# A change to a kernel

A Trainium2 kernel in raw Bass. Each change is traced through the code before it is run; then its result is given, and at the end why.

## The inputs

From the reference program:

~~~python
kernel_name = 'mk_prb_d1_jaxref_r8_bd8a87'
~~~

The reference program's inputs, by name, type and shape:

~~~text
L0_attn_x: float32 [8, 512, 128]
L0_attn_W1q: float32 [128, 128]
L0_attn_b1q: float32 [128]
L0_attn_W2q: float32 [128, 128]
L0_attn_b2q: float32 [128]
L0_attn_W1k: float32 [128, 128]
L0_attn_b1k: float32 [128]
L0_attn_W2k: float32 [128, 128]
L0_attn_b2k: float32 [128]
L0_attn_W1v: float32 [128, 128]
L0_attn_b1v: float32 [128]
L0_attn_W2v: float32 [128, 128]
L0_attn_b2v: float32 [128]
L0_attn_ln_w: float32 [128]
L0_attn_ln_b: float32 [128]
L0_ffn_Ws1: float32 [128, 512]
L0_ffn_bs1: float32 [512]
L0_ffn_Ws2: float32 [256, 128]
L0_ffn_bs2: float32 [128]
L0_ffn_We1: float32 [12, 128, 768]
L0_ffn_be1: float32 [12, 768]
L0_ffn_We2: float32 [12, 384, 128]
L0_ffn_be2: float32 [12, 128]
L0_ffn_Wr: float32 [128, 12]
L0_ffn_br: float32 [12]
~~~

## The kernel

This version passes the check below. Parts that the changes do not touch are left out, as marked.

~~~python
import concourse.bass as bass
from concourse import mybir
from contextlib import ExitStack
P = 128
BATCH, SEQ, D = 8, 512, 128
TOKENS = BATCH * SEQ
TPB = SEQ // P
TILES = TOKENS // P
E, TOP = 12, 2
HS, HR = 2 * D, 3 * D
CS, CR = HS // P, HR // P
SLOTS = 256
SUB = SLOTS // P
EXPERT_TILES = (TOP * TOKENS + E * (SLOTS - 1)) // SLOTS
ALL_SLOTS = EXPERT_TILES * SLOTS
SUBTILES = ALL_SLOTS // P
EPS = 1e-5
INV_SCALE = 1.0 / float(128 * 256) ** 0.5
INV_TAU = 1.0 / 1.5
MASKED = -3.0e38
ASSIGN = TOP * TILES
ET = E * TILES
PAIRS = BATCH // 2
E_PAIRS = EXPERT_TILES // 2
CHUNK = 16
INV_STEPS = ASSIGN // CHUNK
RING = 2
WEIGHT_RING = 4
E_TURNS = (EXPERT_TILES - 2) // WEIGHT_RING
C_ID = 0
C_MASK = C_ID + P
C_BEFORE = C_MASK + SEQ
C_REV = C_BEFORE + P
C_TILE = C_REV + ET
C_IOTA = C_TILE + EXPERT_TILES * E
C_TOKEN = C_IOTA + P
C_ALL = C_TOKEN + ASSIGN
B_1 = 0
B_2 = 3
B_S1 = 5
B_ALL = B_S1 + 2 * CS
R_BR = 0
R_B2V = R_BR + E
R_LNW = R_B2V + D
R_LNB = R_LNW + D
R_BS2 = R_LNB + D
R_ALL = R_BS2 + D
W1_ALL = 2 * HR + 2 * CR
W2_ALL = CR * D + D
def block_kernel(nc, x, w1, w2, ws1, ws2, expert1, expert2, wr, consts, bias_cols, bias_rows, out):
    fp32, fp32r, fp16 = mybir.dt.float32, mybir.dt.float32r, mybir.dt.float16
    i32, u32 = mybir.dt.int32, mybir.dt.uint32
    ALU, ACT, AX = mybir.AluOpType, mybir.ActivationFunctionType, mybir.AxisListType
    ds = bass.ds
    x_tiled = x.rearrange("b (t p) d -> p (b t) d", p=P)
    out_tiled = out.rearrange("b (t p) d -> p (b t) d", p=P)
    xn_rows = nc.dram_tensor("xn_rows", [TOKENS, D], fp32, kind="Internal").ap()
    slot_y = nc.dram_tensor("slot_y", [ALL_SLOTS, D], fp32, kind="Internal").ap()
# ... lines 59 to 63 left out
    with ctx:
        def sb(name, shape, dt=fp32):
            return ctx.enter_context(nc.sbuf_tensor(name, shape, dt))
        def sem(name):
            return ctx.enter_context(nc.semaphore(name))
        def sems(*names):
            return [sem(n) for n in names]
# ... lines 71 to 73 left out
        kT_all = sb("kT_all", [P, TOKENS])
        v_all = sb("v_all", [P, TILES, D])
        acc = sb("acc", [P, TILES, D])
        on_all = x_all
# ... lines 78 to 85 left out
        bcol = sb("bcol", [P, B_ALL])
# ... lines 87 to 95 left out
        half_neg = sb("half_neg", [P, TILES])
# ... lines 97 to 106 left out
        first = sb("first", [P, TILES])
# ... lines 108 to 112 left out
        slot = sb("slot", [P, TOP, TILES], u32)
# ... lines 114 to 117 left out
        weight = sb("weight", [P, TOP, TILES])
        h_sb = sb("h_sb", [P, 2, SEQ])
        kT_st = h_sb
        gate_sb = sb("gate_sb", [P, 2, SEQ])
# ... lines 122 to 136 left out
        e2_sb = [xnT_st[:, 0, :], xnT_st[:, 1, :], spare[:, 0:W2_ALL], spare[:, W2_ALL:2 * W2_ALL]]
        idx_st = sb("idx_st", [P, 2, SUB], u32)
        xs_sb = xn_st[:, :, 0:SUB, :]
        xsT_hi, xsT_lo = sb("xsT_hi", [P, 2, SLOTS], fp32r), sb("xsT_lo", [P, 2, SLOTS], fp32r)
        egate = gate_sb[:, :, 0:SLOTS]
        ys_sb = h_sb[:, 0, :].rearrange("p (u s d) -> p u s d", u=2, d=D)
        o_stats = sb("o_stats", [P, 2 * TPB, 6])
        o_mean, o_rstd, o_shift, o_var_eps, o_diff = (sb(n, [P, 2 * TPB]) for n in ("o_mean", "o_rstd", "o_shift", "o_var_eps", "o_diff"))
        y_st = scratch[:, 0:2 * TOP * SEQ].rearrange("p (u k t d) -> p u k t d", u=2, k=TOP, d=D)
        yidx_st = sb("yidx_st", [P, 2, TOP, TPB], u32)
        bank = [ctx.enter_context(nc.psum_tensor(f"bank{i}", [P, 512], fp32)) for i in range(8)]
        const_in, bias_in, w_in = sems("const_in", "bias_in", "w_in")
        x_in = [sem(f"x_in{q}") for q in range(4)]
        set_up, cast, w_high, w_low = sems("set_up", "cast", "w_high", "w_low")
        a_stat, a_step, a_var, a_rstd, a_shift = sems("a_stat", "a_step", "a_var", "a_rstd", "a_shift")
        a_xn, a_xn_act, a_tr, a_st, a_hi, a_lo, a_lg = sems("a_xn", "a_xn_act", "a_tr", "a_st", "a_hi", "a_lo", "a_lg")
        a_keep = sems("a_keep0", "a_keep1")
        b_h, b_gelu, b_o, b_evac = sems("b_h", "b_gelu", "b_o", "b_evac")
        r_step, r_taken, r_rank, r_slot, r_split, r_owner, r_gap, r_exp = sems(
            "r_step", "r_taken", "r_rank", "r_slot", "r_split", "r_owner", "r_gap", "r_exp")
        i_st, i_high, i_mm, i_done, i_map = sems("i_st", "i_high", "i_mm", "i_done", "i_map")
        e_x, e_st = (sems(f"{n}0", f"{n}1") for n in ("e_x", "e_st"))
        e_w1, e_w2 = ([sem(f"{n}{k}") for k in range(WEIGHT_RING)] for n in ("e_w1", "e_w2"))
        e_idx, e_tr, e_xhi, e_xlo, e_whi, e_wlo = sems("e_idx", "e_tr", "e_xhi", "e_xlo", "e_whi", "e_wlo")
        e_g, e_a, e_gate, e_act, e_y, e_yev = sems("e_g", "e_a", "e_gate", "e_act", "e_y", "e_yev")
        e_side, wait_holder = sems("e_side", "wait_holder")
        c_k, c_s, c_mask, c_o, c_stat, c_step, c_var, c_rstd, c_shift, c_on = sems(
            "c_k", "c_s", "c_mask", "c_o", "c_stat", "c_step", "c_var", "c_rstd", "c_shift", "c_on")
        d_g, d_a, d_gate, d_act, d_y, d_acc = sems("d_g", "d_a", "d_gate", "d_act", "d_y", "d_acc")
        gathered = sems("gathered0", "gathered1")
        f_idx, f_weight, f_w, f_res, f_scaled, f_y0, f_done, stored = sems(
            "f_idx", "f_weight", "f_w", "f_res", "f_scaled", "f_y0", "f_done", "stored")
        B_ITEMS, D_ITEMS = 3 * BATCH, CS * BATCH
        def expert_tile(i, n):
            return WEIGHT_RING * i + n, n % WEIGHT_RING, i + n // WEIGHT_RING, WEIGHT_RING // 2 * i + n // 2
        SIDE_PAIRS = TILES // 2
        QT = TILES // 4
        HALF = TILES // 2
        block = ctx.enter_context(nc.Block())
        @block.sync
        def _(sp):
# ... lines 178 to 183 left out
            sp.dma_start(brow[:, :], bias_rows).then_inc(bias_in, 16)
            sp.dma_start(bcol[:, :], bias_cols).then_inc(bias_in, 16)
            for n in range(3):
                sp.dma_start(w1_sb[:, n * D:(n + 1) * D], w1[n]).then_inc(w_in, 16)
# ... lines 188 to 190 left out
            with sp.Fori(0, PAIRS) as i:
                for u in range(2):
                    b = 2 * i + u
                    sp.wait_ge(a_xn, b + 1 + RING)
                    sp.sem_inc(wait_holder, 1)
                    sp.wait_ge(a_xn_act, b + 1)
                    sp.wait_ge(a_keep[u], 16 * i + 16)
                    sp.dma_start(xn_tiled[:, ds(b * TPB, TPB), :], xn_st[:, u, :, :]).then_inc(a_keep[u], 16)
            def owner_rows(j):
                return ds(sp.value_load(owner[0:1, ds(j, 1)], min_val=0, max_val=E - 1) * P, P)
            def load_first(t):
                j, k, _, _ = t
                rows = owner_rows(j)
                if not (isinstance(j, int) and j < WEIGHT_RING):
                    sp.wait_ge(e_wlo, CR * (j - 1))
                    sp.sem_inc(wait_holder, 1)
                sp.dma_start(e1_sb[k], expert1_rows[rows, :]).then_inc(e_w1[k], 16)
            def load_second(t):
                j, k, _, _ = t
                rows = owner_rows(j)
                if not (isinstance(j, int) and j < WEIGHT_RING):
                    sp.wait_ge(e_yev, j - 1)
                    sp.sem_inc(wait_holder, 1)
                sp.dma_start(e2_sb[k], expert2_rows[rows, :]).then_inc(e_w2[k], 16)
            def store(t):
                j, k, _, _ = t
                sp.wait_ge(e_yev, j + 1 + RING)
                sp.dma_start(slot_y_tiled[:, ds(j * SUB, SUB), :], ys_sb[:, k % 2, :, :]).then_inc(e_st[k % 2], 16)
            sp.wait_ge(r_owner, 1)
            for n in range(2):
                load_first(expert_tile(0, n))
            sp.wait_ge(a_lo, BATCH + RING)
            for n in range(2):
                load_second(expert_tile(0, n))
# ... lines 225 to 228 left out
            TURNS = (EXPERT_TILES - WEIGHT_RING) // WEIGHT_RING
            with sp.Fori(0, TURNS) as i:
                for n in range(WEIGHT_RING):
                    load_first(expert_tile(i, n + WEIGHT_RING))
                    store(expert_tile(i, n))
                    load_second(expert_tile(i, n + WEIGHT_RING))
            for n in range(WEIGHT_RING * TURNS, EXPERT_TILES):
                if n + WEIGHT_RING < EXPERT_TILES:
                    load_first(expert_tile(0, n + WEIGHT_RING))
                    load_second(expert_tile(0, n + WEIGHT_RING))
                store(expert_tile(0, n))
            with sp.Fori(0, BATCH) as b:
                sp.wait_ge(f_done, b + 1 + RING)
                sp.dma_start(out_tiled[:, ds(b * TPB, TPB), :], acc[:, ds(b * TPB, TPB), :]).then_inc(stored, 16)
            sp.wait_ge(stored, 16 * BATCH)
        @block.gpsimd
        def _(pool):
            pool.sem_inc(a_lo, RING)
            nc.gpsimd.memset(half_neg[:, :], -0.5).then_inc(set_up, 1)
            nc.gpsimd.memset(ones16[:, :], 1.0).then_inc(set_up, 1)
            nc.gpsimd.memset(zeros16[:, :], 0.0).then_inc(set_up, 1)
            nc.gpsimd.memset(ones_et[:, :], 1.0).then_inc(set_up, 1)
            pool.wait_ge(set_up, 4)
            for h in range(2):
                at = slice(h * HALF, (h + 1) * HALF)
                pool.wait_ge(a_var, h + 1)
                nc.gpsimd.tensor_tensor(x_rstd[:, at], var_eps[:, at], half_neg[:, at], ALU.pow).then_inc(a_rstd, 1)
            with pool.Fori(0, PAIRS) as i:
                for u in range(2):
                    b = 2 * i + u
                    pool.wait_ge(a_hi, b + 1 + RING)
                    nc.gpsimd.tensor_tensor(xT_lo[:, ds(b * SEQ, SEQ)], xnT_st[:, u, :],
                                            xT_hi[:, ds(b * SEQ, SEQ)].bitcast(fp32), ALU.subtract).then_inc(a_lo, 1)
            pool.wait_ge(w_high, 2)
            nc.gpsimd.tensor_tensor(w1_lo[:, :], w1_sb[:, :], w1_hi[:, :].bitcast(fp32), ALU.subtract).then_inc(w_low, 1)
            nc.gpsimd.tensor_tensor(ws1_lo[:, :], ws1_sb[:, :], ws1_hi[:, :].bitcast(fp32), ALU.subtract).then_inc(w_low, 1)
            def gather_rows(j, u):
                pool.wait_ge(e_tr, j + 1)
                nc.gpsimd.tensor_copy(idx_st[:, u, :], slot_token[:, ds(j * SUB, SUB)]).then_inc(e_idx, 1)
                pool.wait_ge(e_idx, j + 1)
                pool.sem_inc(wait_holder, 1)
                for s in range(SUB):
                    nc.gpsimd.indirect_dma_start(xs_sb[:, u, s, :], None, xn_rows,
                                                 bass.IndirectOffsetOnAxis(ap=idx_st[:, u, s:s + 1], axis=0)).then_inc(e_x[u], 16)
            def prepare(i):
                at = ds(2 * i, 2)
                nc.gpsimd.tensor_tensor(acc[:, at, :], x_all[:, at, :], lnb_bs2[:, :].unsqueeze(1).to_broadcast([P, 2, D]),
                                        ALU.add).then_inc(e_side, 1)
                nc.gpsimd.tensor_tensor(v_all[:, at, :], v_all[:, at, :],
                                        brow[:, R_B2V:R_B2V + D].unsqueeze(1).to_broadcast([P, 2, D]), ALU.add).then_inc(e_side, 1)
            pool.wait_ge(i_map, 1)
            for u in range(2):
                pool.wait_ge(a_keep[u], 16 * PAIRS + 16)
            pool.wait_ge(b_evac, B_ITEMS + RING)
            with pool.Fori(0, SIDE_PAIRS) as i:
                for u in range(2):
                    gather_rows(2 * i + u, u)
                prepare(i)
            with pool.Fori(SIDE_PAIRS, E_PAIRS) as i:
                for u in range(2):
                    gather_rows(2 * i + u, u)
            gather_rows(EXPERT_TILES - 1, 0)
            def gather_back(b, u):
                pool.wait_ge(f_done, b + 1)
                nc.gpsimd.tensor_copy(yidx_st[:, u, :, :], slot[:, :, ds(b * TPB, TPB)]).then_inc(f_idx, 1)
                pool.wait_ge(f_idx, b + 1)
                pool.sem_inc(wait_holder, 1)
                for k in range(TOP):
                    for t in range(TPB):
                        nc.gpsimd.indirect_dma_start(y_st[:, u, k, t, :], None, slot_y,
                                                     bass.IndirectOffsetOnAxis(ap=yidx_st[:, u, k, t:t + 1], axis=0)
                                                     ).then_inc(gathered[u], 16)
            pool.wait_ge(e_st[0], 16 * (EXPERT_TILES - E_PAIRS) + 16)
            pool.wait_ge(e_st[1], 16 * E_PAIRS + 16)
            with pool.Fori(0, PAIRS) as i:
                gather_back(2 * i, 0)
                pool.wait_ge(c_var, i + 1)
                nc.gpsimd.tensor_tensor(o_rstd[:, :], o_var_eps[:, :], half_neg[:, 0:2 * TPB], ALU.pow).then_inc(c_rstd, 1)
                gather_back(2 * i + 1, 1)
        @block.scalar
        def _(act):
            for s in (a_st, a_hi, b_gelu, b_evac, e_xhi, e_gate, c_on, d_gate):
                act.sem_inc(s, RING)
            for h in range(2):
                act.wait_ge(a_shift, h + 1)
                with act.Fori(h * PAIRS // 2, (h + 1) * PAIRS // 2) as i:
                    for u in range(2):
                        b = 2 * i + u
# ... lines 317 to 319 left out
                        nc.scalar.activation(xn_st[:, u, TPB - 1, :], x_all[:, ds(t, 1), :].rearrange("p a d -> p (a d)"), ACT.Identity,
                                             bias=x_shift[:, ds(t, 1)], scale=x_rstd[:, ds(t, 1)]).then_inc(a_xn_act, 1)
                    for u in range(2):
                        b = 2 * i + u
                        act.wait_ge(a_tr, b + 1 + RING)
                        act.wait_ge(a_lg, b + 1)
                        act.wait_ge(a_lo, b + 1)
                        nc.scalar.activation(xnT_st[:, u, :], bank[4 + u][:, :], ACT.Copy).then_inc(a_st, 1)
                        nc.scalar.activation(xT_hi[:, ds(b * SEQ, SEQ)], bank[4 + u][:, :], ACT.Copy).then_inc(a_hi, 1)
            act.wait_ge(w_in, 16 * 8)
            nc.scalar.activation(w1_hi[:, :], w1_sb[:, :], ACT.Copy).then_inc(w_high, 1)
            nc.scalar.activation(ws1_hi[:, :], ws1_sb[:, :], ACT.Copy).then_inc(w_high, 1)
            act.wait_ge(bias_in, 48)
            nc.scalar.mul(qbias[:, :], bcol[:, B_2:B_2 + 1], INV_SCALE).then_inc(w_high, 1)
            act.wait_ge(w_high, 3)
            def gelu(m, n, h):
                act.wait_ge(b_h, m + 1)
                act.wait_ge(b_o, m + 1)
                nc.scalar.activation(h_sb[:, h, :], bank[h][:, :], ACT.Gelu, bias=bcol[:, B_1 + n:B_1 + n + 1]).then_inc(b_gelu, 1)
            def evac(m, b, n, h):
                act.wait_ge(b_o, m + 1 + RING)
                if n == 0:
                    nc.scalar.activation(qT_all[:, ds(b * SEQ, SEQ)], bank[2 + h][:, :], ACT.Identity,
                                         bias=qbias[:, :], scale=INV_SCALE).then_inc(b_evac, 1)
                elif n == 1:
                    nc.scalar.activation(kT_all[:, ds(b * SEQ, SEQ)], bank[2 + h][:, :], ACT.Identity,
                                         bias=bcol[:, B_2 + 1:B_2 + 2]).then_inc(b_evac, 1)
                else:
                    nc.scalar.activation(v_all[:, ds(b * TPB, TPB), :],
                                         bank[2 + h][:, :].rearrange("p (t d) -> p t d", d=D), ACT.Copy).then_inc(b_evac, 1)
            def qkv_pair(i):
                for k in range(6):
                    gelu(6 * i + k, k % 3, k % 2)
                    if k:
                        evac(6 * i + k - 1, 2 * i + (k - 1) // 3, (k - 1) % 3, (k - 1) % 2)
                evac(6 * i + 5, 2 * i + 1, 2, 1)
# ... lines 356 to 361 left out
            def weight_high(t, c):
                j, k, use, _ = t
                if c == 0:
                    act.wait_ge(e_w1[k], 16 * use + 16)
                at = slice(c * 2 * P, (c + 1) * 2 * P)
                nc.scalar.activation(e1_hi[:, k % 2, at], e1_sb[k][:, at], ACT.Copy).then_inc(e_whi, 1)
            def rows_high(t):
                j, u = t[0], t[1] % 2
                act.wait_ge(e_tr, j + 1 + RING)
                nc.scalar.activation(xsT_hi[:, u, :], bank[2 + u][:, 0:SLOTS], ACT.Copy).then_inc(e_xhi, 1)
            def expert_gates(t, after):
                j, u = t[0], t[1] % 2
                for c in range(CR):
                    m = CR * j + c
                    g = (CR * u + c) % 2
                    act.wait_ge(e_g, m + 1)
                    act.wait_ge(e_act, m + 1)
                    nc.scalar.activation(egate[:, g, :], bank[4 + g][:, 0:SLOTS], ACT.Gelu,
                                         bias=eb1[:, u, CR + c:CR + c + 1]).then_inc(e_gate, 1)
                    if after:
                        if c == 1:
                            rows_high(after)
                        weight_high(after, c)
            for c in range(CR):
                weight_high(expert_tile(0, 0), c)
            rows_high(expert_tile(0, 0))
            expert_gates(expert_tile(0, 0), expert_tile(0, 1))
            with act.Fori(0, E_TURNS) as i:
                for n in range(1, 1 + WEIGHT_RING):
                    expert_gates(expert_tile(i, n), expert_tile(i, n + 1))
            for n in range(1 + WEIGHT_RING * E_TURNS, EXPERT_TILES):
                expert_gates(expert_tile(0, n), expert_tile(0, n + 1) if n + 1 < EXPERT_TILES else None)
            def y_scale(b, u):
                act.wait_ge(gathered[u], 16 * TOP * TPB * (b // 2 + 1) if isinstance(b, int) else 16 * TOP * TPB * (turn[0] + 1))
                for k in range(TOP):
                    for t in range(TPB):
                        last = nc.scalar.activation(y_st[:, u, k, t, :], y_st[:, u, k, t, :], ACT.Copy,
                                                    scale=weight[:, k, ds(b * TPB + t, 1)])
                last.then_inc(f_scaled, 1)
            turn = [None]
            act.wait_ge(f_weight, 1)
            act.wait_ge(e_st[0], 16 * (EXPERT_TILES - E_PAIRS) + 16)
            act.wait_ge(e_st[1], 16 * E_PAIRS + 16)
            act.wait_ge(e_side, 2 * SIDE_PAIRS)
            with act.Fori(0, PAIRS) as i:
                turn[0] = i
                for u in range(2):
                    b = 2 * i + u
                    act.wait_ge(c_o, b + 1)
                    nc.scalar.activation(kT_st[:, u, :], kT_all[:, ds(b * SEQ, SEQ)], ACT.Copy).then_inc(c_k, 1)
                for k in range(2 * CS):
                    m = 2 * CS * i + k
                    c = k % CS
                    act.wait_ge(d_g, m + 1)
                    act.wait_ge(d_act, m + 1)
                    nc.scalar.activation(gate_sb[:, k % 2, :], bank[4 + k % 2][:, :], ACT.Gelu,
                                         bias=bcol[:, B_S1 + CS + c:B_S1 + CS + c + 1]).then_inc(d_gate, 1)
                    if k == 0:
                        act.wait_ge(c_shift, i + 1)
                        for u in range(2):
                            for t in range(TPB):
                                s = u * TPB + t
                                last = nc.scalar.activation(on_all[:, ds((2 * i + u) * TPB + t, 1), :].rearrange("p a d -> p (a d)"),
                                                            bank[u][:, t * D:(t + 1) * D], ACT.Identity,
                                                            bias=o_shift[:, s:s + 1], scale=o_rstd[:, s:s + 1])
                            last.then_inc(c_on, 1)
                y_scale(2 * i, 0)
                y_scale(2 * i + 1, 1)
        @block.vector
        def _(dve):
            steps = [0]
            def step(ins):
                steps[0] += 1
                ins.then_inc(r_step, 1)
                dve.wait_ge(r_step, steps[0])
            def moments(stats, mean, var, dif, counter, base, made):
                even, odd = stats[:, :, 1], stats[:, :, 4]
                nc.vector.tensor_tensor(mean, even, odd, ALU.add).then_inc(counter, 1)
                nc.vector.tensor_tensor(dif, even, odd, ALU.subtract).then_inc(counter, 1)
                nc.vector.tensor_tensor(var, stats[:, :, 2], stats[:, :, 5], ALU.add).then_inc(counter, 1)
                dve.wait_ge(counter, base + 3)
                nc.vector.tensor_tensor(dif, dif, dif, ALU.mult).then_inc(counter, 1)
                nc.vector.tensor_scalar(var, var, 1.0 / D, EPS, ALU.mult, ALU.add).then_inc(counter, 1)
                nc.vector.tensor_scalar(mean, mean, 0.5, None, ALU.mult).then_inc(counter, 1)
                dve.wait_ge(counter, base + 6)
                nc.vector.scalar_tensor_tensor(var, dif, 0.25, var, ALU.mult, ALU.add).then_inc(made, 1)
            for s in (a_xn, e_act, e_xlo, e_yev, c_mask, d_act, d_acc, f_done):
                dve.sem_inc(s, RING)
            dve.sem_inc(e_wlo, RING * CR)
            for h in range(2):
                for q in (2 * h, 2 * h + 1):
                    dve.wait_ge(x_in[q], 16)
                    with dve.Fori(q * QT // 2, (q + 1) * QT // 2) as t:
                        for s in range(2):
                            last = nc.vector.bn_stats(x_stats[:, ds(2 * t + s, 1), :].rearrange("p a d -> p (a d)"),
                                                      x_all[:, ds(2 * t + s, 1), :].rearrange("p a d -> p (a d)"))
                        last.then_inc(a_stat, 1)
                dve.wait_ge(a_stat, (h + 1) * HALF // 2)
                at = slice(h * HALF, (h + 1) * HALF)
                moments(x_stats[:, at, :], x_mean[:, at], var_eps[:, at], diff[:, at], a_step, 6 * h, a_var)
            for h in range(2):
                at = slice(h * HALF, (h + 1) * HALF)
                dve.wait_ge(a_rstd, h + 1)
                nc.vector.scalar_tensor_tensor(x_shift[:, at], x_mean[:, at], -1.0, x_rstd[:, at], ALU.mult, ALU.mult).then_inc(a_shift, 1)
                with dve.Fori(h * PAIRS // 2, (h + 1) * PAIRS // 2) as i:
                    for u in range(2):
# ... lines 468 to 470 left out
                        for t in range(TPB - 1):
                            last = nc.vector.tensor_scalar(xn_st[:, u, t, :],
                                                           x_all[:, ds(b * TPB + t, 1), :].rearrange("p a d -> p (a d)"),
                                                           x_mean[:, ds(b * TPB + t, 1)], x_rstd[:, ds(b * TPB + t, 1)],
                                                           ALU.subtract, ALU.mult)
                        last.then_inc(a_xn, 1)
            dve.wait_ge(const_in, 16)
            dve.wait_ge(bias_in, 48)
            nc.vector.tensor_copy(before16[:, :], cst[:, C_BEFORE:C_BEFORE + P]).then_inc(cast, 1)
            nc.vector.tensor_copy(iota16[:, :], cst[:, C_IOTA:C_IOTA + P]).then_inc(cast, 1)
            nc.vector.tensor_tensor(lnb_bs2[:, :], brow[:, R_LNB:R_LNB + D], brow[:, R_BS2:R_BS2 + D], ALU.add).then_inc(cast, 1)
            def et(ap):
                return ap.rearrange("p (e t) -> p e t", t=TILES)
            def te(ap):
                return ap.rearrange("p (e t) -> p t e", t=TILES)
            def over_e(ap):
                return ap.unsqueeze(1).to_broadcast([P, E, TILES])
            def over_t(ap):
                return ap.unsqueeze(2).to_broadcast([P, E, TILES])
# ... lines 490 to 557 left out
            def weight_low(t, c):
                j, k, use, _ = t
                if c == 0:
                    dve.wait_ge(e_w1[k], 16 * use + 16)
                    nc.vector.tensor_copy(eb1[:, k % 2, :], e1_sb[k][:, 2 * HR:W1_ALL])
                dve.wait_ge(e_whi, CR * j + c + 1)
                at = slice(c * 2 * P, (c + 1) * 2 * P)
                nc.vector.tensor_tensor(e1_lo[:, k % 2, at], e1_sb[k][:, at], e1_hi[:, k % 2, at].bitcast(fp32),
                                        ALU.subtract).then_inc(e_wlo, 1)
            def rows_low(t):
                j, u = t[0], t[1] % 2
                dve.wait_ge(e_xhi, j + 1 + RING)
                nc.vector.tensor_tensor(xsT_lo[:, u, :], bank[2 + u][:, 0:SLOTS], xsT_hi[:, u, :].bitcast(fp32),
                                        ALU.subtract).then_inc(e_xlo, 1)
# ... lines 572 to 586 left out
            def expert_rows(t):
                j, k, _, pair = t
                u = k % 2
                dve.wait_ge(e_y, j + 1 + RING)
                dve.wait_ge(e_st[u], 16 * pair + 16)
                for s in range(SUB):
                    last = nc.vector.tensor_tensor(ys_sb[:, u, s, :], bank[u][:, s * D:(s + 1) * D], e2_sb[k][:, CR * D:W2_ALL], ALU.add)
                last.then_inc(e_yev, 1)
# ... lines 595 to 606 left out
            def scores_out(i, k):
                u, j = k // TPB, k % TPB
                w = SEQ - j * P
                dve.wait_ge(c_s, 2 * TPB * i + k + 1)
                nc.vector.tensor_tensor(sT[:, u, j, 0:w], bank[2 + k % 2][:, 0:w], mask[:, 0:w], ALU.mult).then_inc(c_mask, 1)
            def row_stats(b, u):
                dve.wait_ge(c_o, b + 1 + RING)
                for t in range(TPB):
                    last = nc.vector.bn_stats(o_stats[:, u * TPB + t, :], bank[u][:, t * D:(t + 1) * D])
                last.then_inc(c_stat, 1)
            def shared_act(i, k):
                m = 2 * CS * i + k
                c = k % CS
                dve.wait_ge(d_a, m + 1)
                dve.wait_ge(d_gate, m + 1 + RING)
                if c == 0:
                    dve.wait_ge(d_y, 2 * i + k // CS + 1)
                nc.vector.scalar_tensor_tensor(act_sb[:, k // CS, c, :], bank[6 + k % 2][:, :], bcol[:, B_S1 + c:B_S1 + c + 1],
                                               gate_sb[:, k % 2, :], ALU.add, ALU.mult).then_inc(d_act, 1)
            def add_attention(b):
                at = ds(b * TPB, TPB)
                dve.wait_ge(c_on, b + 1 + RING)
                nc.vector.tensor_tensor(on_all[:, at, :], on_all[:, at, :],
                                        brow[:, R_LNW:R_LNW + D].unsqueeze(1).to_broadcast([P, TPB, D]), ALU.mult).then_inc(f_w, 1)
                dve.wait_ge(f_w, b + 1)
                nc.vector.tensor_tensor(acc[:, at, :], acc[:, at, :], on_all[:, at, :], ALU.add).then_inc(f_res, 1)
            def add_shared(b, u):
                at = ds(b * TPB, TPB)
                dve.wait_ge(d_y, b + 1 + RING)
                dve.wait_ge(f_res, b + 1)
                nc.vector.tensor_tensor(acc[:, at, :], acc[:, at, :], bank[2 + u][:, :].rearrange("p (t d) -> p t d", d=D),
                                        ALU.add).then_inc(d_acc, 1)
            def add_experts(b, u):
                at = ds(b * TPB, TPB)
                dve.wait_ge(f_scaled, b + 1)
                dve.wait_ge(d_acc, b + 1 + RING)
                nc.vector.tensor_tensor(acc[:, at, :], acc[:, at, :], y_st[:, u, 0, :, :], ALU.add).then_inc(f_y0, 1)
                dve.wait_ge(f_y0, b + 1)
                nc.vector.tensor_tensor(acc[:, at, :], acc[:, at, :], y_st[:, u, 1, :, :], ALU.add).then_inc(f_done, 1)
            dve.wait_ge(e_side, 2 * SIDE_PAIRS)
            with dve.Fori(0, PAIRS) as i:
                for k in range(TPB + 2):
                    scores_out(i, k)
                row_stats(2 * i, 0)
                for k in range(TPB + 2, 2 * TPB):
                    scores_out(i, k)
                row_stats(2 * i + 1, 1)
                dve.wait_ge(c_stat, 2 * i + 2)
                moments(o_stats[:, :, :], o_mean[:, :], o_var_eps[:, :], o_diff[:, :], c_step, 6 * i, c_var)
                shared_act(i, 0)
                dve.wait_ge(c_rstd, i + 1)
                nc.vector.scalar_tensor_tensor(o_shift[:, :], o_mean[:, :], -1.0, o_rstd[:, :], ALU.mult, ALU.mult).then_inc(c_shift, 1)
                for k in range(1, CS + 1):
                    shared_act(i, k)
                add_attention(2 * i)
                add_attention(2 * i + 1)
                for k in range(CS + 1, 2 * CS):
                    shared_act(i, k)
                for u in range(2):
                    add_shared(2 * i + u, u)
                for u in range(2):
                    add_experts(2 * i + u, u)
        @block.tensor
        def _(pe):
            mm = nc.tensor.matmul
            for s in (a_tr, a_lg, b_o, i_mm, e_tr, e_y, c_o, d_y):
                pe.sem_inc(s, RING)
            def split_mm(dst, w_high, w_low, x_high, x_low):
                mm(dst, w_high, x_high, start=True, stop=False)
                mm(dst, w_high, x_low, start=False, stop=False)
                return mm(dst, w_low, x_high, start=False, stop=True)
            pe.wait_ge(const_in, 16)
            pe.wait_ge(bias_in, 48)
            with pe.Fori(0, PAIRS) as i:
                for u in range(2):
                    b = 2 * i + u
                    pe.wait_ge(a_xn, b + 1 + RING)
                    pe.wait_ge(a_xn_act, b + 1)
                    pe.wait_ge(a_hi, b + 1)
                    for t in range(TPB):
                        last = nc.tensor.transpose(bank[4 + u][:, t * P:(t + 1) * P], xn_st[:, u, t, :], ident)
                    last.then_inc(a_tr, 1)
                for u in range(2):
                    b = 2 * i + u
                    pe.wait_ge(a_st, b + 1 + RING)
                    for t in range(TPB):
                        last = mm(bank[6][:, ds((b * TPB + t) * E, E)], xnT_st[:, u, t * P:(t + 1) * P], wr_sb[:, :],
                                  start=True, stop=True)
                    last.then_inc(a_lg, 1)
            def hidden(m, b, n, h):
                pe.wait_ge(b_gelu, m + 1)
                split_mm(bank[h][:, :], w1_hi[:, n * D:(n + 1) * D], w1_lo[:, n * D:(n + 1) * D],
                         xT_hi[:, ds(b * SEQ, SEQ)], xT_lo[:, ds(b * SEQ, SEQ)]).then_inc(b_h, 1)
            def second(m, n, h):
                pe.wait_ge(b_gelu, m + 1 + RING)
                pe.wait_ge(b_evac, m + 1)
                if n < 2:
                    mm(bank[2 + h][:, :], w2_sb[:, n, :], h_sb[:, h, :], start=True, stop=True).then_inc(b_o, 1)
                else:
                    for t in range(TPB):
                        last = mm(bank[2 + h][:, t * D:(t + 1) * D], h_sb[:, h, t * P:(t + 1) * P], w2_sb[:, n, :],
                                  start=True, stop=True)
                    last.then_inc(b_o, 1)
            def qkv_pair(i):
                for k in range(6):
                    hidden(6 * i + k, 2 * i + k // 3, k % 3, k % 2)
                    if k:
                        second(6 * i + k - 1, (k - 1) % 3, (k - 1) % 2)
                second(6 * i + 5, 2, 1)
# ... lines 716 to 733 left out
            def slot_transposes(t):
                j, k, _, pair = t
                u = k % 2
                pe.wait_ge(e_x[u], 16 * SUB * pair + 16 * SUB)
                pe.wait_ge(e_xlo, j + 1)
                for s in range(SUB):
                    last = nc.tensor.transpose(bank[2 + u][:, s * P:(s + 1) * P], xs_sb[:, u, s, :], ident)
                last.then_inc(e_tr, 1)
# ... lines 742 to 754 left out
            def expert_down(t, c):
                j, k, use, _ = t
                u = k % 2
                if c == 0:
                    pe.wait_ge(e_w2[k], 16 * use + 16)
                    pe.wait_ge(e_yev, j + 1)
                pe.wait_ge(e_act, CR * j + c + 1 + RING)
                for s in range(SUB):
                    last = mm(bank[u][:, s * D:(s + 1) * D], eact[:, u, c, s * P:(s + 1) * P], e2_sb[k][:, c * D:(c + 1) * D],
                              start=(c == 0 and s == 0), stop=(c == CR - 1 and s == SUB - 1))
                if c == CR - 1:
                    last.then_inc(e_y, 1)
            def expert(t, before, after):
                for c in range(CR):
                    expert_up(t, c)
                    if c == 1 and after:
                        slot_transposes(after)
                    if before:
                        expert_down(before, c)
# ... lines 774 to 777 left out
            with pe.Fori(0, E_TURNS) as i:
                for n in range(1, 1 + WEIGHT_RING):
                    expert(expert_tile(i, n), expert_tile(i, n - 1), expert_tile(i, n + 1))
            for n in range(1 + WEIGHT_RING * E_TURNS, EXPERT_TILES):
                expert(expert_tile(0, n), expert_tile(0, n - 1), expert_tile(0, n + 1) if n + 1 < EXPERT_TILES else None)
            for c in range(CR):
                expert_down(expert_tile(0, EXPERT_TILES - 1), c)
            def scores(i, k):
                u, j = k // TPB, k % TPB
                b = 2 * i + u
                if j == 0:
                    pe.wait_ge(c_k, b + 1)
                pe.wait_ge(c_mask, 2 * TPB * i + k + 1)
                mm(bank[2 + k % 2][:, 0:SEQ - j * P], kT_st[:, u, j * P:(j + 1) * P],
                   qT_all[:, ds(b * SEQ + j * P, SEQ - j * P)], start=True, stop=True).then_inc(c_s, 1)
            def attend(i, u):
                b = 2 * i + u
                pe.wait_ge(c_mask, 2 * TPB * i + TPB * (u + 1) + RING)
                pe.wait_ge(c_on, b + 1)
                for t in range(TPB):
                    for j in range(t + 1):
                        last = mm(bank[u][:, t * D:(t + 1) * D], sT[:, u, j, (t - j) * P:(t - j + 1) * P],
                                  v_all[:, ds(b * TPB + j, 1), :].rearrange("p a d -> p (a d)"), start=(j == 0), stop=(j == t))
                last.then_inc(c_o, 1)
            def shared_up(i, k):
                m = 2 * CS * i + k
                c = k % CS
                at = ds((2 * i + k // CS) * SEQ, SEQ)
                pe.wait_ge(d_gate, m + 1)
                cols = slice(HS + c * P, HS + (c + 1) * P)
                split_mm(bank[4 + k % 2][:, :], ws1_hi[:, cols], ws1_lo[:, cols], xT_hi[:, at], xT_lo[:, at]).then_inc(d_g, 1)
                pe.wait_ge(d_act, m + 1)
                cols = slice(c * P, (c + 1) * P)
                split_mm(bank[6 + k % 2][:, :], ws1_hi[:, cols], ws1_lo[:, cols], xT_hi[:, at], xT_lo[:, at]).then_inc(d_a, 1)
            def shared_down(i, u):
                pe.wait_ge(d_act, 2 * CS * i + CS * (u + 1) + RING)
                pe.wait_ge(c_mask, 2 * TPB * (i + 1) + RING)
                for t in range(TPB):
                    for c in range(CS):
                        last = mm(bank[2 + u][:, t * D:(t + 1) * D], act_sb[:, u, c, t * P:(t + 1) * P], ws2_sb[:, c, :],
                                  start=(c == 0), stop=(c == CS - 1))
                last.then_inc(d_y, 1)
            pe.wait_ge(e_yev, EXPERT_TILES + RING)
            pe.wait_ge(e_side, 2 * SIDE_PAIRS)
            with pe.Fori(0, PAIRS) as i:
                pe.wait_ge(d_acc, 2 * i + RING)
                for k in range(TPB + 2):
                    scores(i, k)
                attend(i, 0)
                for k in range(TPB + 2, 2 * TPB):
                    scores(i, k)
                attend(i, 1)
                for k in range(CS + 1):
                    shared_up(i, k)
                shared_down(i, 0)
# ... lines 833 to 835 left out
def kernel(**inputs):
# ... lines 837 to 839 left out
    def a(name):
        return np.ascontiguousarray(inputs["L0_" + name])
# ... lines 842 to 850 left out
    c[:, C_TOKEN:C_ALL] = np.tile(np.arange(TILES), TOP)[None, :] * P + row - TOKENS // 2
# ... lines 852 to 865 left out
    args = [nc.dram_tensor(f"in_{n}", v.shape, mybir.dt.from_np(v.dtype), kind="ExternalInput").ap() for n, v in arrays.items()]
    out = nc.dram_tensor("out_0", (BATCH, SEQ, D), mybir.dt.float32, kind="ExternalOutput").ap()
# ... lines 868 to 871 left out
~~~

## The check

Each version is built for the chip and then run in the instruction-level simulator with its race detector on. The run must end, and the outputs must be finite and agree with the reference within bounds. A version can fail by a data race, a semaphore race, a deadlock, NaN or inf, wrong values, a read of memory that it has not written, or a refusal by the build. The simulator fills memory that was never written with NaN and refuses most reads of bytes that still belong to an earlier tile.

## Change 1, to the kernel above

~~~diff
--- before.py
+++ after.py
@@ -143,7 +143,6 @@
         o_stats = sb("o_stats", [P, 2 * TPB, 6])
         o_mean, o_rstd, o_shift, o_var_eps, o_diff = (sb(n, [P, 2 * TPB]) for n in ("o_mean", "o_rstd", "o_shift", "o_var_eps", "o_diff"))
         y_st = scratch[:, 0:2 * TOP * SEQ].rearrange("p (u k t d) -> p u k t d", u=2, k=TOP, d=D)
-        yidx_st = sb("yidx_st", [P, 2, TOP, TPB], u32)
         bank = [ctx.enter_context(nc.psum_tensor(f"bank{i}", [P, 512], fp32)) for i in range(8)]
         const_in, bias_in, w_in = sems("const_in", "bias_in", "w_in")
         x_in = [sem(f"x_in{q}") for q in range(4)]
@@ -163,9 +162,9 @@
         c_k, c_s, c_mask, c_o, c_stat, c_step, c_var, c_rstd, c_shift, c_on = sems(
             "c_k", "c_s", "c_mask", "c_o", "c_stat", "c_step", "c_var", "c_rstd", "c_shift", "c_on")
         d_g, d_a, d_gate, d_act, d_y, d_acc = sems("d_g", "d_a", "d_gate", "d_act", "d_y", "d_acc")
-        gathered = sems("gathered0", "gathered1")
-        f_idx, f_weight, f_w, f_res, f_scaled, f_y0, f_done, stored = sems(
-            "f_idx", "f_weight", "f_w", "f_res", "f_scaled", "f_y0", "f_done", "stored")
+        gathered = [sems(f"gathered{u}0", f"gathered{u}1") for u in range(2)]
+        f_weight, f_scaled, f_w, f_y0, f_y1, f_res, stored = sems(
+            "f_weight", "f_scaled", "f_w", "f_y0", "f_y1", "f_res", "stored")
         B_ITEMS, D_ITEMS = 3 * BATCH, CS * BATCH
         def expert_tile(i, n):
             return WEIGHT_RING * i + n, n % WEIGHT_RING, i + n // WEIGHT_RING, WEIGHT_RING // 2 * i + n // 2
@@ -238,7 +237,7 @@
                     load_second(expert_tile(0, n + WEIGHT_RING))
                 store(expert_tile(0, n))
             with sp.Fori(0, BATCH) as b:
-                sp.wait_ge(f_done, b + 1 + RING)
+                sp.wait_ge(f_res, b + 1)
                 sp.dma_start(out_tiled[:, ds(b * TPB, TPB), :], acc[:, ds(b * TPB, TPB), :]).then_inc(stored, 16)
             sp.wait_ge(stored, 16 * BATCH)
         @block.gpsimd
@@ -288,23 +287,19 @@
                 for u in range(2):
                     gather_rows(2 * i + u, u)
             gather_rows(EXPERT_TILES - 1, 0)
-            def gather_back(b, u):
-                pool.wait_ge(f_done, b + 1)
-                nc.gpsimd.tensor_copy(yidx_st[:, u, :, :], slot[:, :, ds(b * TPB, TPB)]).then_inc(f_idx, 1)
-                pool.wait_ge(f_idx, b + 1)
-                pool.sem_inc(wait_holder, 1)
+            pool.wait_ge(e_st[0], 16 * (EXPERT_TILES - E_PAIRS) + 16)
+            pool.wait_ge(e_st[1], 16 * E_PAIRS + 16)
+            for b in range(BATCH):
+                if b >= 2:
+                    pool.wait_ge(f_y1, b - 1)
                 for k in range(TOP):
                     for t in range(TPB):
-                        nc.gpsimd.indirect_dma_start(y_st[:, u, k, t, :], None, slot_y,
-                                                     bass.IndirectOffsetOnAxis(ap=yidx_st[:, u, k, t:t + 1], axis=0)
-                                                     ).then_inc(gathered[u], 16)
-            pool.wait_ge(e_st[0], 16 * (EXPERT_TILES - E_PAIRS) + 16)
-            pool.wait_ge(e_st[1], 16 * E_PAIRS + 16)
-            with pool.Fori(0, PAIRS) as i:
-                gather_back(2 * i, 0)
-                pool.wait_ge(c_var, i + 1)
-                nc.gpsimd.tensor_tensor(o_rstd[:, :], o_var_eps[:, :], half_neg[:, 0:2 * TPB], ALU.pow).then_inc(c_rstd, 1)
-                gather_back(2 * i + 1, 1)
+                        nc.gpsimd.indirect_dma_start(y_st[:, b % 2, k, t, :], None, slot_y,
+                                                     bass.IndirectOffsetOnAxis(ap=slot[:, k, b * TPB + t:b * TPB + t + 1], axis=0)
+                                                     ).then_inc(gathered[b % 2][k], 16)
+                        if b % 2 == 1 and (k, t) == (0, 1):
+                            pool.wait_ge(c_var, b // 2 + 1)
+                            nc.gpsimd.tensor_tensor(o_rstd[:, :], o_var_eps[:, :], half_neg[:, 0:2 * TPB], ALU.pow).then_inc(c_rstd, 1)
         @block.scalar
         def _(act):
             for s in (a_st, a_hi, b_gelu, b_evac, e_xhi, e_gate, c_on, d_gate):
@@ -391,42 +386,57 @@
                     expert_gates(expert_tile(i, n), expert_tile(i, n + 1))
             for n in range(1 + WEIGHT_RING * E_TURNS, EXPERT_TILES):
                 expert_gates(expert_tile(0, n), expert_tile(0, n + 1) if n + 1 < EXPERT_TILES else None)
-            def y_scale(b, u):
-                act.wait_ge(gathered[u], 16 * TOP * TPB * (b // 2 + 1) if isinstance(b, int) else 16 * TOP * TPB * (turn[0] + 1))
-                for k in range(TOP):
-                    for t in range(TPB):
-                        last = nc.scalar.activation(y_st[:, u, k, t, :], y_st[:, u, k, t, :], ACT.Copy,
-                                                    scale=weight[:, k, ds(b * TPB + t, 1)])
+            def scale_rows(b, u, turn, k):
+                act.wait_ge(gathered[u][k], 16 * TPB * turn + 16 * TPB)
+                for t in range(TPB):
+                    last = nc.scalar.activation(y_st[:, u, k, t, :], y_st[:, u, k, t, :], ACT.Copy,
+                                                scale=weight[:, k, ds(b * TPB + t, 1)])
                 last.then_inc(f_scaled, 1)
-            turn = [None]
+            def keys(b, u):
+                act.wait_ge(c_o, b + 1)
+                nc.scalar.activation(kT_st[:, u, :], kT_all[:, ds(b * SEQ, SEQ)], ACT.Copy).then_inc(c_k, 1)
+            def shared_gate(i, k):
+                m = 2 * CS * i + k
+                c = k % CS
+                act.wait_ge(d_g, m + 1)
+                act.wait_ge(d_act, m + 1)
+                nc.scalar.activation(gate_sb[:, k % 2, :], bank[4 + k % 2][:, :], ACT.Gelu,
+                                     bias=bcol[:, B_S1 + CS + c:B_S1 + CS + c + 1]).then_inc(d_gate, 1)
+            def attention_rows(i, u):
+                act.wait_ge(c_shift, i + 1)
+                for t in range(TPB):
+                    s = u * TPB + t
+                    last = nc.scalar.activation(on_all[:, ds((2 * i + u) * TPB + t, 1), :].rearrange("p a d -> p (a d)"),
+                                                bank[u][:, t * D:(t + 1) * D], ACT.Identity,
+                                                bias=o_shift[:, s:s + 1], scale=o_rstd[:, s:s + 1])
+                last.then_inc(c_on, 1)
+            def tail_turn(i, first, last):
+                if not first:
+                    for k in range(TOP):
+                        scale_rows(2 * i - 1, 1, i - 1, k)
+                shared_gate(i, 0)
+                if not last:
+                    keys(2 * i + 2, 0)
+                    keys(2 * i + 3, 1)
+                shared_gate(i, 1)
+                scale_rows(2 * i, 0, i, 0)
+                shared_gate(i, 2)
+                scale_rows(2 * i, 0, i, 1)
+                shared_gate(i, 3)
+                attention_rows(i, 0)
+                attention_rows(i, 1)
             act.wait_ge(f_weight, 1)
             act.wait_ge(e_st[0], 16 * (EXPERT_TILES - E_PAIRS) + 16)
             act.wait_ge(e_st[1], 16 * E_PAIRS + 16)
             act.wait_ge(e_side, 2 * SIDE_PAIRS)
-            with act.Fori(0, PAIRS) as i:
-                turn[0] = i
-                for u in range(2):
-                    b = 2 * i + u
-                    act.wait_ge(c_o, b + 1)
-                    nc.scalar.activation(kT_st[:, u, :], kT_all[:, ds(b * SEQ, SEQ)], ACT.Copy).then_inc(c_k, 1)
-                for k in range(2 * CS):
-                    m = 2 * CS * i + k
-                    c = k % CS
-                    act.wait_ge(d_g, m + 1)
-                    act.wait_ge(d_act, m + 1)
-                    nc.scalar.activation(gate_sb[:, k % 2, :], bank[4 + k % 2][:, :], ACT.Gelu,
-                                         bias=bcol[:, B_S1 + CS + c:B_S1 + CS + c + 1]).then_inc(d_gate, 1)
-                    if k == 0:
-                        act.wait_ge(c_shift, i + 1)
-                        for u in range(2):
-                            for t in range(TPB):
-                                s = u * TPB + t
-                                last = nc.scalar.activation(on_all[:, ds((2 * i + u) * TPB + t, 1), :].rearrange("p a d -> p (a d)"),
-                                                            bank[u][:, t * D:(t + 1) * D], ACT.Identity,
-                                                            bias=o_shift[:, s:s + 1], scale=o_rstd[:, s:s + 1])
-                            last.then_inc(c_on, 1)
-                y_scale(2 * i, 0)
-                y_scale(2 * i + 1, 1)
+            keys(0, 0)
+            keys(1, 1)
+            tail_turn(0, True, False)
+            with act.Fori(1, PAIRS - 1) as i:
+                tail_turn(i, False, False)
+            tail_turn(PAIRS - 1, False, True)
+            for k in range(TOP):
+                scale_rows(BATCH - 1, 1, PAIRS - 1, k)
         @block.vector
         def _(dve):
             steps = [0]
@@ -445,7 +455,7 @@
                 nc.vector.tensor_scalar(mean, mean, 0.5, None, ALU.mult).then_inc(counter, 1)
                 dve.wait_ge(counter, base + 6)
                 nc.vector.scalar_tensor_tensor(var, dif, 0.25, var, ALU.mult, ALU.add).then_inc(made, 1)
-            for s in (a_xn, e_act, e_xlo, e_yev, c_mask, d_act, d_acc, f_done):
+            for s in (a_xn, e_act, e_xlo, e_yev, c_mask, d_act, d_acc):
                 dve.sem_inc(s, RING)
             dve.sem_inc(e_wlo, RING * CR)
             for h in range(2):
@@ -629,43 +639,56 @@
                 nc.vector.tensor_tensor(on_all[:, at, :], on_all[:, at, :],
                                         brow[:, R_LNW:R_LNW + D].unsqueeze(1).to_broadcast([P, TPB, D]), ALU.mult).then_inc(f_w, 1)
                 dve.wait_ge(f_w, b + 1)
+                dve.wait_ge(f_y1, b + 1)
+                dve.wait_ge(d_acc, b + 1 + RING)
                 nc.vector.tensor_tensor(acc[:, at, :], acc[:, at, :], on_all[:, at, :], ALU.add).then_inc(f_res, 1)
             def add_shared(b, u):
                 at = ds(b * TPB, TPB)
                 dve.wait_ge(d_y, b + 1 + RING)
-                dve.wait_ge(f_res, b + 1)
+                if u == 0:
+                    dve.wait_ge(f_y1, b + 1)
                 nc.vector.tensor_tensor(acc[:, at, :], acc[:, at, :], bank[2 + u][:, :].rearrange("p (t d) -> p t d", d=D),
                                         ALU.add).then_inc(d_acc, 1)
             def add_experts(b, u):
                 at = ds(b * TPB, TPB)
-                dve.wait_ge(f_scaled, b + 1)
-                dve.wait_ge(d_acc, b + 1 + RING)
-                nc.vector.tensor_tensor(acc[:, at, :], acc[:, at, :], y_st[:, u, 0, :, :], ALU.add).then_inc(f_y0, 1)
-                dve.wait_ge(f_y0, b + 1)
-                nc.vector.tensor_tensor(acc[:, at, :], acc[:, at, :], y_st[:, u, 1, :, :], ALU.add).then_inc(f_done, 1)
-            dve.wait_ge(e_side, 2 * SIDE_PAIRS)
-            with dve.Fori(0, PAIRS) as i:
+                if u == 1:
+                    dve.wait_ge(d_acc, b + 1 + RING)
+                for k, done in enumerate((f_y0, f_y1)):
+                    dve.wait_ge(f_scaled, TOP * b + k + 1)
+                    if k == 1:
+                        dve.wait_ge(f_y0, b + 1)
+                    nc.vector.tensor_tensor(acc[:, at, :], acc[:, at, :], y_st[:, u, k, :, :], ALU.add).then_inc(done, 1)
+            def tail_turn(i, first):
                 for k in range(TPB + 2):
                     scores_out(i, k)
+                if not first:
+                    add_attention(2 * i - 2)
                 row_stats(2 * i, 0)
                 for k in range(TPB + 2, 2 * TPB):
                     scores_out(i, k)
+                if not first:
+                    add_experts(2 * i - 1, 1)
                 row_stats(2 * i + 1, 1)
                 dve.wait_ge(c_stat, 2 * i + 2)
                 moments(o_stats[:, :, :], o_mean[:, :], o_var_eps[:, :], o_diff[:, :], c_step, 6 * i, c_var)
                 shared_act(i, 0)
                 dve.wait_ge(c_rstd, i + 1)
                 nc.vector.scalar_tensor_tensor(o_shift[:, :], o_mean[:, :], -1.0, o_rstd[:, :], ALU.mult, ALU.mult).then_inc(c_shift, 1)
-                for k in range(1, CS + 1):
-                    shared_act(i, k)
-                add_attention(2 * i)
-                add_attention(2 * i + 1)
-                for k in range(CS + 1, 2 * CS):
-                    shared_act(i, k)
-                for u in range(2):
-                    add_shared(2 * i + u, u)
-                for u in range(2):
-                    add_experts(2 * i + u, u)
+                shared_act(i, 1)
+                if not first:
+                    add_attention(2 * i - 1)
+                shared_act(i, 2)
+                add_experts(2 * i, 0)
+                add_shared(2 * i, 0)
+                shared_act(i, 3)
+                add_shared(2 * i + 1, 1)
+            dve.wait_ge(e_side, 2 * SIDE_PAIRS)
+            tail_turn(0, True)
+            with dve.Fori(1, PAIRS) as i:
+                tail_turn(i, False)
+            add_attention(BATCH - 2)
+            add_experts(BATCH - 1, 1)
+            add_attention(BATCH - 1)
         @block.tensor
         def _(pe):
             mm = nc.tensor.matmul
@@ -784,9 +807,11 @@
                 expert_down(expert_tile(0, EXPERT_TILES - 1), c)
             def scores(i, k):
                 u, j = k // TPB, k % TPB
-                b = 2 * i + u
+                b, b0 = 2 * i + u, 2 * i
                 if j == 0:
                     pe.wait_ge(c_k, b + 1)
+                if k < 2:
+                    pe.wait_ge(d_acc, b0 + k + 1)
                 pe.wait_ge(c_mask, 2 * TPB * i + k + 1)
                 mm(bank[2 + k % 2][:, 0:SEQ - j * P], kT_st[:, u, j * P:(j + 1) * P],
                    qT_all[:, ds(b * SEQ + j * P, SEQ - j * P)], start=True, stop=True).then_inc(c_s, 1)
@@ -820,7 +845,6 @@
             pe.wait_ge(e_yev, EXPERT_TILES + RING)
             pe.wait_ge(e_side, 2 * SIDE_PAIRS)
             with pe.Fori(0, PAIRS) as i:
-                pe.wait_ge(d_acc, 2 * i + RING)
                 for k in range(TPB + 2):
                     scores(i, k)
                 attend(i, 0)
~~~

### Trace

1. Hunks in order.
- `yidx_st` is removed.
- `gathered` becomes four semaphores `[u][k]`. `f_idx` and `f_done` go, and `f_y1` comes.
- SP's output loop waits `f_res, b + 1`.
- Pool: gathers are unrolled over eight batches, index straight from `slot`, paced by `f_y1`. The `o_rstd` power sits inside odd batches.
- ACT: the tail is split into `scale_rows`, `keys`, `shared_gate`, `attention_rows` and `tail_turn`.
- DVE: the `f_done` preset goes. `acc` is now summed experts/shared/attention, skewed by a turn.
- PE: the `d_acc` wait moves into `scores` for `k < 2`.

2. Indices and names. `slot` is `[P, TOP, TILES]` u32, so `slot[:, k, b*TPB+t:b*TPB+t+1]` is a `[P, 1]` u32 operand like `idx_st[:, u, s:s + 1]`, with `b` a Python int. The last is column 31 of 32. Pool's removed `tensor_copy` read the same `slot` bytes after the same earlier waits (`i_map`, both `e_st`). The two removed waits go with it: `f_idx` guarded only the copy, and `f_done` guarded reuse and is replaced by `f_y1`. The producer lines of `slot` are left out. No printed line rewrites it in the tail.

3. Is `y_st` overwritten too early? Batch 0 and 1 take slots 0 and 1 freely, as the old wait `f_done, b+1` did with a preset of 2. Batch 2 waits `f_y1 >= 1`: `add_experts(0,0)` has finished its k=1 add, which follows k=0 through `f_y0`. Batch 7 waits `f_y1 >= 6`, meaning batch 5 is done. DVE increments in order 0, then (1,2), (3,4), (5,6), then 7, so the count names the batch.

4. Can a `gathered` count be met by the wrong DMAs? Each `[u][k]` gets 4 × 16 = 64 per turn, and the wait is `64*turn + 64`. A later turn's gathers come only after `f_y1`, hence after `f_scaled`, hence after ACT's wait. So 64 means all four DMAs in full, as the Trainium skill (DMA page) requires of a shared semaphore: only the full count means landed data. The maximum is 256.

5. `f_scaled` order. ACT turn 0 scales (0,k0), (0,k1); turn 1 scales (1,k0), (1,k1), (2,k0), (2,k1); the end scales (7,·). Counts are 1, 2, 3, 4, 5, 6 … 16, and DVE waits `TOP*b + k + 1`: 1, 2 for b=0; 15, 16 for b=7. The increment sits on the last activation of four. The skill's PSUM page calls the ScalarE queue strict FIFO.

6. The `acc` chain, every write. Pool's initial value is covered by `e_side`. Even b: experts k=0, k=1 (`f_y0`), shared (`f_y1 >= b+1`), attention (`d_acc >= b+1+RING`). For b=2 in turn 1, `f_y1 >= 3` counts experts 0, 1, 2. Odd b: shared first, which needs no `f_y1`; then experts under `d_acc >= b+1+RING`, then attention under `f_y1 >= b+1`. `f_res` runs 1..8 in batch order (0 and 1 in turn 1, …, 6, 7 at the end) with no preset, matching SP's `b + 1`. Addition order changes only rounding.

7. PSUM banks 2 and 3. `scores(i,0)` waits `d_acc >= 2i+1`; less the preset of 2 this is 2i−1 real adds, so `add_shared(2i-2,0)` has read bank 2. `scores(i,1)` waits 2i+2, or 2i real, covering bank 3. For i=0 the thresholds 1 and 2 are met by the preset; for i=3, 7 and 8 ask for 5 and 6 adds. Later k are paced by `c_mask`. Each wait falls exactly on its bank.

8. Banks 0 and 1, `o_rstd`, `o_shift`. `attention_rows(i-1,1)` is now last in ACT's turn, and DVE's `add_attention(2i-1)` comes after `moments` of turn i. Could Pool then rewrite `o_rstd` under ACT's read? `moments` follows `row_stats(2i+1,1)`, which waits `c_o >= 2i+2+RING`. `attend(i,1)` waited `c_on >= 2i+2`, i.e. 2i real, so both earlier row sets were finished. Hence `c_var = i+1` is later than ACT's reads, and so is the `o_shift` write. ACT reads bank u only after `c_shift`, later than both `row_stats`. `o_var_eps` is rewritten only after DVE's own `c_rstd` wait of the previous turn.

9. `kT_st`. `keys(2i+2,0)` waits `c_o >= 2i+3`: `attend(i,0)` done, and scores 0..3 precede it on PE. `keys(2i+3,1)` waits 2i+4: `attend(i,1)` done, after scores 7. The skill's TensorE page has matmuls complete in program order. `c_k` goes to 2i+4 for the next turn. `sT` rewrites in turn i+1 follow the DVE `c_o` waits of turn i.

10. Deadlock, turn 0. PE scores, attends, then `shared_up(0)`. ACT gates 0, copies keys 2 and 3, gates 1, scales (0,k0), gates 2, scales (0,k1), gates 3. DVE does `moments`, act 0, waits `c_rstd`; Pool has issued batch 0 and two gathers of batch 1, then sees `c_var >= 1`. `shared_up(2)` asks `d_act >= 3`, one real, from act 0. `shared_down(0,0)` asks two real, acts 0 and 1. Act 2 needs gate 2; experts 0 need ACT's k1 scale, placed before gate 3; then shared 0, act 3. The PE lines 833 to 835 are left out; the remaining `shared_up(3)` and second down need acts 1 and 3, neither waiting on them in a circle by the printed DVE order.

11. Deadlock, a middle turn i=1. ACT's first act scales batch 1, whose gathers need only `c_var >= 1`. DVE: scores_out 0..5, attention 0 (`c_on` real 1), stats 2, scores_out 6 and 7, experts 1 gives `f_y1 = 2`, stats 3, moments. Pool: batch 2 at `f_y1 >= 1` (turn 0), batch 3 at 2, then `c_var >= 2`. Attention 1 needs `c_on` real 2 from turn 0. Experts 2 need ACT's scale of batch 2. No link points forward. Last turn: ACT skips `keys`, then rows 6 and 7, then batch 7; Pool's batch 7 needs `f_y1 >= 6`, given by experts 5 in turn 3 before `moments`, and then `c_var >= 4`. DVE ends with attention 6, experts 7, attention 7. Everything drains.

12. Gate and act rings. `shared_gate` keeps both waits, so `gate_sb[k%2]` is free after `shared_act(m-2)`. `act_sb[u]` keeps its `d_y` wait. Register offsets such as `(2*i-1)*TPB` have minimum 4 since `Fori(1, …)`. SBUF shrinks, and semaphores grow by one.

13. Pool no longer puts `sem_inc(wait_holder, 1)` between the wait and the indirect DMA. `wait_holder` is waited on nowhere in print, and SP's `store` issues a DMA straight after its waits, so no ordering is lost.

14. Forecast: a pass. The riskiest access is Pool's write of `o_rstd` while ACT's last rows have moved later; `attend`'s `pe.wait_ge(c_on, b + 1)` followed by `row_stats`' `c_o` wait closes it. Residual risk is the builder's handling of the direct `slot` index and the unseen lines.

Verdict before the run: it passes the check (chance of passing: 84 in 100).

### Result

The version passed the check.

## Why change 1 passed

A near version failed with a semaphore race:

~~~text
SemaphoreRace: Activation (I-1484) waits for semaphore $184 gathered0 >= 64, which can be met by Pool (I-785) (incremented it to 16), Pool (I-788) (incremented it to 32), Pool (I-791) (incremented it to 48), Pool (I-794) (incremented it to 64) and also by Pool (I-797) (incremented it to 80), Pool (I-800) (incremented it to 96), Pool (I-803) (incremented it to 112), Pool (I-806) (incremented it to 128): on hardware the wait may pass after either.
~~~

From that version to this one:

~~~diff
--- before.py
+++ after.py
@@ -163,5 +163,5 @@
             "c_k", "c_s", "c_mask", "c_o", "c_stat", "c_step", "c_var", "c_rstd", "c_shift", "c_on")
         d_g, d_a, d_gate, d_act, d_y, d_acc = sems("d_g", "d_a", "d_gate", "d_act", "d_y", "d_acc")
-        gathered = sems("gathered0", "gathered1")
+        gathered = [sems(f"gathered{u}0", f"gathered{u}1") for u in range(2)]
         f_weight, f_scaled, f_w, f_y0, f_y1, f_res, stored = sems(
             "f_weight", "f_scaled", "f_w", "f_y0", "f_y1", "f_res", "stored")
@@ -297,5 +297,5 @@
                         nc.gpsimd.indirect_dma_start(y_st[:, b % 2, k, t, :], None, slot_y,
                                                      bass.IndirectOffsetOnAxis(ap=slot[:, k, b * TPB + t:b * TPB + t + 1], axis=0)
-                                                     ).then_inc(gathered[b % 2], 16)
+                                                     ).then_inc(gathered[b % 2][k], 16)
                         if b % 2 == 1 and (k, t) == (0, 1):
                             pool.wait_ge(c_var, b // 2 + 1)
@@ -388,5 +388,5 @@
                 expert_gates(expert_tile(0, n), expert_tile(0, n + 1) if n + 1 < EXPERT_TILES else None)
             def scale_rows(b, u, turn, k):
-                act.wait_ge(gathered[u], 16 * TOP * TPB * turn + 16 * TPB * (k + 1))
+                act.wait_ge(gathered[u][k], 16 * TPB * turn + 16 * TPB)
                 for t in range(TPB):
                     last = nc.scalar.activation(y_st[:, u, k, t, :], y_st[:, u, k, t, :], ACT.Copy,
~~~

The weakest place is the wait on the gathers. ACT now scales the `k = 0` rows of a batch when Pool, with no wait between the two groups, may already have issued the four `k = 1` gathers.

The near version counted both on `gathered[u]`: `16 * TOP * TPB * turn + 16 * TPB * (k + 1)` is 64 for `turn = 0, k = 0`. Eight DMAs raise that semaphore to 128. The message lists the first four (16 to 64) and the next four (80 to 128) as able to meet `gathered0 >= 64`.

The DMA page gives the rule: DMAs need not complete in the order in which they are issued, and a semaphore shared by DMAs in flight can reach a count through a later DMA's early increments. ACT could then scale rows that had not landed.

Here `gathered[b % 2][k]` receives only the four DMAs of one `k`, so `16 * TPB * turn + 16 * TPB` is the full count of everything issued on it: 64, 128, 192, 256. The next turn's four cannot start early, because `pool.wait_ge(f_y1, b - 1)` needs the DVE adds, which need `f_scaled`, which follows this wait. The kernel before change 1 waited for all eight, `16 * TOP * TPB`, so one semaphore per `u` sufficed there.

The trace in hindsight. The forecast was right. Step 4 decided it: four DMAs of 16 per `[u][k]` and turn, the wait at the full 64, and the next turn's gathers held back by `f_y1`. That is the very place where the near version failed, although step 14 named `o_rstd` as the riskiest access instead.



Step 2 left the producer of `slot` to lines not printed, step 10 left the rest of PE's turn likewise, and step 13 inferred from the printed lines alone that `wait_holder` orders nothing. The pass settles, for the checker, the direct `slot` index, the absence of a deadlock and the dropped `wait_holder` increment. A run on the chip: not run.

To carry over. When a consumer's wait on a group of DMAs is split into waits on parts of the group, check that every wait asks for the full count of its part, and that each part has its own semaphore or that every increment which a wait does not count is ordered after that wait or after the increments it counts.
